# A change to a kernel

A Trainium2 kernel in raw Bass. Each change is traced through the code before it is run; then its result is given, and at the end why.

## The inputs

From the reference program:

~~~python
kernel_name = 'mk_vit_tower_d2_tok_img1024_r4_39a4b9'
~~~

The reference program's inputs, by name, type and shape:

~~~text
x: float32 [32, 3, 96, 96]
L0_tok_W: float32 [256, 768]
L0_tok_b: float32 [256]
L0_attn_wq: float32 [256, 256]
L0_attn_wk: float32 [256, 256]
L0_attn_wv: float32 [256, 256]
L0_attn_wo: float32 [256, 256]
L0_ffn_w1: float32 [1024, 256]
L0_ffn_conv_w: float32 [1024, 1, 3]
L0_ffn_conv_b: float32 [1024]
L0_ffn_w2: float32 [256, 1024]
L1_attn_a_params: float32 [128]
L1_attn_B_w: float32 [256, 256]
L1_attn_C_w: float32 [256, 256]
L1_attn_D: float32 [256]
L1_ffn_W_exp: float32 [256, 1024]
L1_ffn_b_exp: float32 [1024]
L1_ffn_up_weights: float32 [10, 512, 2, 2]
L1_ffn_up_bias: float32 [1024]
L1_ffn_down_weights: float32 [10, 512, 2, 2]
L1_ffn_W_con: float32 [1024, 256]
L1_ffn_b_con: float32 [256]
L1_ffn_down_bias: float32 [256]
~~~

## The kernel

This version passes the check below. Parts that the changes do not touch are left out, as marked.

~~~python
from contextlib import ExitStack
import numpy as np
import concourse.bass as bass
from concourse import mybir
F32 = mybir.dt.float32
BF16 = mybir.dt.bfloat16
I32 = mybir.dt.int32
ALU = mybir.AluOpType
ACT = mybir.ActivationFunctionType
AX_X = mybir.AxisListType.X
P = 128
IMGS, SIDE, PATCH, CH = 32, 96, 16, 3
T = (SIDE // PATCH) ** 2
NTOK = IMGS * T
NT = NTOK // P
D = 256
DC = D // P
IN = PATCH * PATCH * CH
INC = IN // P
H, DK = 16, 16
HID = 1024
HC = HID // P
G = 4
GT = NTOK // G
GI = IMGS // G
# ... lines 26 to 28 left out
ROUND = 1.5 * 2.0**23
EPS = 1e-5
LOGB = 7
# ... lines 32 to 37 stand in the diff
SCALE_BATCHES = [(0, NTOK // 2 // P), (NTOK // 2 // P, 6), (6, NT)]
TILES_AFTER = {4: LN_GROUPS[2], 7: LN_GROUPS[3]}
TRIPLES = [(c, 3 * k, min(3, 8 - 3 * k)) for c in range(2) for k in range(3)]
# ... lines 41 to 44 left out
QKV_ORDER = [(0, 1, 2)] * (G - 1) + [(0, 2, 1)]
FIRST = STEP_QUADS.index(None)
# ... lines 47 to 51 left out
def vit_tower(nc, d, out):
    with ExitStack() as ctx:
        def sb(name, shape, dt=F32):
            return ctx.enter_context(nc.sbuf_tensor(name, shape, dt))
        def sem(name):
            return ctx.enter_context(nc.semaphore(name))
        wide = ctx.enter_context(nc.psum_tensor("wide", [P, 4, 512], F32))
        rows_pair = ctx.enter_context(nc.psum_tensor("rows", [P, 2, 512], F32))
        rows = [rows_pair[:, i, :] for i in range(2)]
        turn = [ctx.enter_context(nc.psum_tensor(f"turn{i}", [P, 512], F32)) for i in range(2)]
        h = sb("h", [P, NT, D])
# ... lines 63 to 75 stand in the diff
            if len(shape) == 1:
                return v
            names = "abcd"[:len(shape)]
            return v.rearrange(f"p ({' '.join(names)}) -> p {' '.join(names)}",
                               **{k: s for k, s in zip(names[1:], shape[1:])})
        x_in = view(region_x, 0, NT, INC, P)
        k2 = view(region_x, 0, DC, 2, NTOK)
        hq = region_x[:, 0:HC * NTOK // 2].bitcast(BF16).rearrange("p (m t) -> p m t", m=HC)
        down_tab = view(region_x, 0, 2032)
        con_a = view(region_x, 2032, HC, D)
        con_b = view(region_x, 2032 + 2048, HC, D)
        qT = view(region_h, 0, DC, NTOK)
        vm = view(region_h, DC * NTOK, DC, IMGS, 3 * T)
        h2 = view(region_h, 0, HC, NTOK)
        xq = region_h[:, (HC - 1) * NTOK:HC * NTOK].bitcast(BF16).rearrange("p (j d) -> p j d", j=NT)
        qk_raw = [view(region_r, 0, DC, GT), view(region_r, 576, DC, GT)]
        qk_swap = [view(region_r, 1152, DC, GT), view(region_r, 4032, DC, GT)]
        qk_cos = [view(region_r, 1728, DC, GT), view(region_r, 2304, DC, GT)]
        k_rot = view(region_r, 2880, DC, GT)
        sm = [view(region_x, DC * 2 * NTOK + H * T * i, H, T) for i in range(2)]
        pr = [view(region_x, DC * 2 * NTOK + H * T * (2 + i), H, T) for i in range(2)]
        u_flat = u[:, :, :].rearrange("p j d -> p (j d)")
        on = [view(u_flat, 256 * i, H, DK) for i in range(2)]
        ptb = [view(u_flat, 512 + 512 * i, 4, P) for i in range(2)]
        pts = [view(u_flat, 1536 + 256 * i, 2, P) for i in range(2)]
        oT = xT
        conv_a = [view(region_r, 576 * i, 2 * GT) for i in range(3)]
        conv_y = [view(region_r, 1728 + 576 * i, 2 * GT) for i in range(3)]
        conv_t = [view(region_r, 3456 + 576 * i, 2 * GT) for i in range(2)]
        ssm_t = [view(region_r, i * 2 * GT, 2, GT) for i in range(6)]
        up_z = view(region_r, 0, HC, D + 2)
        dft = view(region_e, 0, DC, D)
        dft_inv = view(region_e, 512, DC, D)
        b_in = view(region_e, 1024, DC, D)
        c_in = view(region_e, 1536, DC, D)
        up_e = view(region_e, 0, HC, D + 2)
        up_tab = view(region_e, HC * (D + 2), 2032)
        down_u = [view(region_e, 0, 1024), view(region_e, 1024, 512)]
        con_w = view(region_e, 1536, HC, D)
        w_tok = view(region_w, 0, INC, D)
        q4 = view(region_w, 0, DC, P)
        p4 = view(region_w, 256, H, 32)
        pt4 = view(region_w, 768, 4, P)
# ... lines 119 to 121 left out
        w2q = sb("w2q", [P, HC, D], BF16)
        fb = sb("fb", [P, DC, D])
        cf = sb("cf", [P, DC, D])
        w_up = sb("w_up", [P, DC, HID])
# ... lines 126 to 132 left out
        scan_mask = sb("scan_mask", [P, 2 * GT])
# ... lines 134 to 137 left out
        inv_rows = sb("inv_rows", [P, NTOK])
# ... lines 139 to 141 left out
        stat = sb("stat", [P, 2, 6])
        mv = sb("mv", [P, NT, 2])
# ... lines 144 to 150 left out
        q_sc = sb("q_sc", [P, 6, NT])
# ... lines 152 to 154 left out
        cw = sb("cw", [P, HC, 3])
        up_bias = sb("up_bias", [P, HC])
        w1_raw = w_up[:, :, :].rearrange("p c n -> p (c n)")
# ... lines 158 to 164 stand in the diff
            at[0] += n
            return consts[:, at[0] - n:at[0]]
        ident = part(P)
        cos_t, sin_t = part(T), part(T)
        k_mask, v_mask, v4_mask = part(2), part(3), part(4)
        causal, causal4 = part(T), part(32)
        ind3, ind4 = part(8), part(8)
        conv_w = vecs[:, 0:24].rearrange("p (m k) -> p m k", k=3)
        conv_b = vecs[:, 24:32]
        up_b = vecs[:, 32:40]
        x_up = vecs[:, 40:88].rearrange("p (s q r c) -> p s q r c", s=3, q=4, r=2)
        x_down = vecs[:, 88:136].rearrange("p (s q r c) -> p s q r c", s=3, q=4, r=2)
        names = """ld_wtok0 ld_wtok1 ld_wtok2 ld_consts ld_vecs ld_bias ld_qkv ld_w1 ld_w2 ld_ssm ld_wo ld_rows ld_up
            ld_down ld_con st_out
            dve act pool
            tok_ps tok_h ln_mv ln_rstd qk_swapped rope hb_ok ln_x lnq_x ln_ps ln_t qkv_ps qk_raw qk_cos rope_q rope_k v_mask
            sc_ps sc_sm sm_max sm_sub sm_exp vt_ps vt_sb pt_ps pt_sb o_ps o_on ot_ps ot_sb
            q4_ok vbd_ones
            wo_ps wo_h xq_ok xq_ps xq_t f1_ps f1_a f1_y0 f1_y1 f1_y f1_h2 mx_ok mx_ps mx_sc ms_ps ms_sb q_mul
            q2_ok f2_ps f2_h du_ok fb_ps fwd_g scan_ok bwd_a bwd_b spec_ok cf_ps cf_h
            up_ps up_g dn_ps dn_o
            w_sum w_tot w_clip w_ok cw_ok ssm_ps ssm_sb lam_ps lam_sb pow_ok bf_even bf_t bf_ps bf_z bf_mul bf_add bf_zz bf_tr bf_w
            dbf_u dbf_c dbf_ps dbf_w ones_ok mask_ok idb_ok du_in""".split()
        names += [f"ld_x{j}" for j in range(NT)]
        S = {n: sem(n) for n in names}
        count = {n: 0 for n in names}
        def inc(ins, name):
            count[name] += 1
            ins.then_inc(S[name], 1)
            return count[name]
        block = ctx.enter_context(nc.Block())
        def dve_program(dve):
            tt, ts, stt = dve.tensor_tensor, dve.tensor_scalar, dve.scalar_tensor_tensor
            def step(ins):
                dve.wait_ge(S["dve"], inc(ins, "dve"))
            def stats(j):
                step(dve.bn_stats(stat[:, j % 2, :], h[:, j, :]))
                inc(dve.bn_aggr(mv[:, j, :], stat[:, j % 2, :]), "ln_mv")
            def magnitudes(n):
                dve.wait_ge(S[("ld_w1", "ld_w2")[n]], 16)
                inc(dve.tensor_reduce(tiny[:, 2 + n:3 + n], (w1_raw, w2_raw)[n], AX_X, ALU.add, apply_absolute_value=True), "w_sum")
            def weight_scales():
                dve.wait_ge(S["w_tot"], 1)
                step(ts(tiny[:, 4:6], wide[:, 3, 0:2], 1.0 / (HID * D), 1e-5, ALU.mult, ALU.max))
# ... lines 209 to 211 left out
            def clip(n):
                w = (w1_raw, w2_raw)[n]
                step(ts(w, w, tiny[:, 6 + n:7 + n], 1.0, ALU.mult, ALU.min))
                inc(ts(w, w, -1.0, ROUND, ALU.max, ALU.add), "w_clip")
            def eigenvalues():
# ... lines 217 to 219 left out
                n = inc(dve.tensor_copy(om, rows[1][:, 0:1]), "lam_sb")
                dve.wait_ge(S["lam_sb"], n)
                step(tt(om2, om, om, ALU.mult))
                step(ts(den, om2, 1.0, None, ALU.add))
                step(dve.reciprocal(den, den))
                step(ts(neg2, om, -2.0, None, ALU.mult))
                step(ts(om2, om2, -1.0, 1.0, ALU.mult, ALU.add))
                dve.memset(pr_[:, 0:1], 1.0)
                dve.memset(pi_[:, 0:1], 0.0)
                tt(pr_[:, 1:2], om2, den, ALU.mult)
                step(tt(pi_[:, 1:2], neg2, den, ALU.mult))
            def double_powers(m):
# ... lines 232 to 237 left out
                stt(pr_[:, b], pr_[:, a], cm, tiny[:, 16:16 + n], ALU.mult, ALU.subtract)
                step(stt(pi_[:, b], pi_[:, a], cm, tiny[:, 32:32 + n], ALU.mult, ALU.add))
# ... lines 240 to 245 left out
            for j in range(NT):
                dve.wait_ge(S["tok_ps"], j + 1)
                n = inc(tt(h[:, j, :], tok_bank(j), bias_tok[:, :], ALU.add), "tok_h")
                dve.wait_ge(S["tok_h"], n)
                stats(j)
# ... lines 251 to 254 left out
            def softmax(n):
                dst, mask, keys = (sm4[:, :, :], causal4, 32) if n == FIRST else (sm[n % 2], causal, T)
# ... lines 257 to 259 left out
                for c in range(DC):
                    src = wide[:, :, c * 2 * keys:(c + 1) * 2 * keys].rearrange("p r (j k) -> p r j k", j=2)
# ... lines 262 to 295 left out
            def across_up(n):
                stage, k = divmod(n, HC)
                dst, src = ((up_z, up_e), (up_e, up_z), (up_z, up_e))[stage]
# ... lines 299 to 312 left out
            for g in range(G):
                cols = slice(g * GT, (g + 1) * GT)
                for a in range(2):
# ... lines 316 to 318 left out
                    dve.wait_ge(S["qk_raw"], i + 1)
                    if i >= 2:
                        dve.wait_ge(S["rope"], i - 1)
                    n = inc(dve.stream_shuffle(qk_swap[i % 2], qk_raw[i % 2], [x ^ 1 for x in range(32)]), "qk_swapped")
                    dve.wait_ge(S["qk_swapped"], n)
                    step(tt(images(qk_swap[i % 2]), images(qk_swap[i % 2]), sin_t.unsqueeze(1).broadcast_to([P, 2 * GI, T]), ALU.mult))
                    dve.wait_ge(S["qk_cos"], i + 1)
                    if a == 0:
                        inc(tt(qT[:, :, cols], qk_swap[i % 2], qk_cos[i % 2], ALU.add), "rope")
                    else:
                        if g:
                            dve.wait_ge(S["rope_k"], 2 * g)
                        n = inc(tt(k_rot, qk_swap[i % 2], qk_cos[i % 2], ALU.add), "rope")
                        dve.wait_ge(S["rope"], n)
# ... lines 333 to 337 left out
            dve.wait_ge(S["rope"], 2 * G)
# ... lines 339 to 357 left out
            def quantise(g):
                lo, hi = LN_GROUPS[g]
                dve.wait_ge(S["ln_rstd"], G + g + 1)
                for j in range(lo, hi):
                    ins = inc(ts(u[:, j, :], h[:, j, :], mv[:, j, 0:1], rstd[:, j:j + 1], ALU.subtract, ALU.mult), "lnq_x")
                dve.wait_ge(S["lnq_x"], ins)
# ... lines 364 to 379 left out
            def dequantise(n):
                half = n // HC
# ... lines 382 to 384 left out
                if n % HC == 0:
                    dve.wait_ge(S["xq_t"], HALF_TILES[half])
                if n == 0:
                    dve.wait_ge(S["bf_tr"], HC)
                inc(tt(conv_a[n % 3].rearrange("p (q t) -> p q t", q=2), wide[:, 2 * (n % 2):2 * (n % 2) + 2, 0:GT],
                       inv_rows[:, 2 * GT * half:2 * GT * (half + 1)].rearrange("p (q t) -> p q t", q=2), ALU.mult), "f1_a")
            def convolve(n):
# ... lines 392 to 394 left out
                if n in DVE_TAPS:
                    dve.wait_ge(S["f1_y0"], n + 1)
                    step(stt(y[:, :, 1:T], a[:, :, 0:T - 1], cw[:, m, 0:1], y[:, :, 1:T], ALU.mult, ALU.add))
                else:
                    dve.wait_ge(S["f1_y1"], pool_taps_before(n) + 1)
                inc(stt(y[:, :, 0:T - 1], a[:, :, 1:T], cw[:, m, 2:3], y[:, :, 0:T - 1], ALU.mult, ALU.add), "f1_y")
            def largest(batch, piece=0, pieces=1):
                lo, hi = (0, NTOK // 2) if batch == 0 else (max(NTOK // 2, SCALE_BATCHES[batch][0] * P), SCALE_BATCHES[batch][1] * P)
                lo, hi = lo + (hi - lo) * piece // pieces, lo + (hi - lo) * (piece + 1) // pieces
                dve.wait_ge(S["f1_h2"], HC if batch == 0 else 2 * HC)
                ins = dve.tensor_reduce(inv_rows[:, lo:hi], h2[:, :, lo:hi].rearrange("p m t -> p t m"), AX_X, ALU.max,
                                         apply_absolute_value=True)
                if piece == pieces - 1:
                    inc(ins, "mx_ok")
            def token_scales(batch):
                lo, hi = SCALE_BATCHES[batch]
                dve.wait_ge(S["mx_ps"], batch + 1)
                n = hi - lo
                step(dve.tensor_reduce(q_sc[:, 0, lo:hi], turn[0][:, 0:n * P].rearrange("p (j t) -> p j t", j=n), AX_X, ALU.max))
                step(ts(q_sc[:, 5, lo:hi], q_sc[:, 0, lo:hi], 1e-5, 1.0 / 127.0, ALU.max, ALU.mult))
                inc(dve.reciprocal(q_sc[:, 4, lo:hi], q_sc[:, 5, lo:hi]), "mx_sc")
                step(ts(q_sc[:, 1, lo:hi], q_sc[:, 5, lo:hi], tiny[:, 5:6], None, ALU.mult))
            def quantise_hidden(j):
                tile = slice(j * P, j * P + P)
                if j in POOL_TILES:
                    dve.wait_ge(S["q_mul"], POOL_TILES.index(j) + 1)
                else:
                    dve.wait_ge(S["ms_sb"], 1 + [lo <= j < hi for lo, hi in SCALE_BATCHES].index(True))
                    if j >= 2:
                        dve.wait_ge(S["q2_ok"], j - 1)
                    step(tt(q_tmp[j % 2], h2[:, :, tile], inv_rows[:, tile].unsqueeze(1).broadcast_to([P, HC, P]), ALU.mult))
# ... lines 426 to 432 stand in the diff
            dequantise(1)
            for n in range(2 * HC):
# ... lines 435 to 439 left out
                if HC <= n < HC + 3:
                    largest(0, n - HC, 3)
                if n == HC + 4:
# ... lines 443 to 470 stand in the diff
                if g >= 2:
                    dve.wait_ge(S["spec_ok"], g - 1)
                tt(t0.rearrange("p c (i t) -> p c i t", t=T), b.rearrange("p c (i t) -> p c i t", t=T),
                   powers[:, 0, :].unsqueeze(1).unsqueeze(1).broadcast_to([P, 2, GI, T]), ALU.mult)
                tt(ph(t1[:, 0]), ph(b[:, 1]), powered(powers_d[:, 0, :], GI), ALU.mult)
                n = inc(tt(ph(t1[:, 1]), ph(b[:, 0]), powered(powers_d[:, 1, :], GI), ALU.mult), "fwd_g")
                dve.wait_ge(S["fwd_g"], n)
                step(tt(t0, t0, t1, ALU.add))
                if g >= 2:
                    dve.wait_ge(S["bwd_b"], g - 1)
                n = inc(dve.tensor_tensor_scan(t2.rearrange("p c t -> p (c t)"), scan_mask[:, :],
                                               t0.rearrange("p c t -> p (c t)"), 0.0, ALU.mult, ALU.add), "scan_ok")
                dve.wait_ge(S["scan_ok"], n)
                inc(tt(t0.rearrange("p c (i t) -> p c i t", t=T), t2.rearrange("p c (i t) -> p c i t", t=T),
                       powers[:, 0, :].unsqueeze(1).unsqueeze(1).broadcast_to([P, 2, GI, T]), ALU.mult), "bwd_a")
            def rotate_forth(g):
# ... lines 487 to 494 stand in the diff
            def add_states(lo, hi):
# ... lines 496 to 513 stand in the diff
            dve.wait_ge(S["ld_con"], 16)
            for n, (dst, src) in enumerate(((con_b, con_a), (con_a, con_b), (con_b, con_a))):
                ins = across(LOGB + 2 - n, dst, src, lambda q, r, c: x_down[:, 2 - n, q, c, r:r + 1])
# ... lines 517 to 520 left out
            for j in range(NT):
                dve.wait_ge(S["dn_ps"], j + 1)
                dve.wait_ge(S["hb_ok"], j + 1)
                inc(tt(u[:, j, :], rows[j % 2][:, 0:D], h[:, j, :], ALU.add), "dn_o")
        block.vector(dve_program)
        @block.sync
        def _(sp):
            def load_x(*tiles):
                for j in tiles:
                    sp.dma_start(x_in[:, j], d["x"][j].rearrange("p (k t) -> p k t", k=INC)).then_inc(S[f"ld_x{j}"], 16)
            load_x(0)
            for i in range(3):
                src = d["w_tok"].rearrange("p (k n) -> p k n", k=INC)[:, 2 * i:2 * i + 2, :]
                sp.dma_start(w_tok[:, 2 * i:2 * i + 2, :], src).then_inc(S[f"ld_wtok{i}"], 16)
# ... lines 535 to 556 left out
            for s in range(LOGB):
                n = 16 << s
                q, lo = P >> s, 1 << s
                src = d[f"up{s}"].unsqueeze(1).broadcast_to([q, lo, n])
                sp.dma_start(up_tab[:, at_f:at_f + n], src).then_inc(S["ld_up"], 16)
                at_f += n
            sp.wait_ge(S["f2_ps"], NT)
            sp.dma_start(con_a, d["w_con"].rearrange("p (b n) -> p b n", b=HC)).then_inc(S["ld_con"], 16)
            at_f = 0
            for s in range(LOGB - 1, -1, -1):
                n = 16 << (LOGB - 1 - s)
                hi, q = P >> (s + 1), 2 << s
                src = d[f"down{s}"].unsqueeze(0).broadcast_to([hi, q, n])
                sp.dma_start(down_tab[:, at_f:at_f + n], src).then_inc(S["ld_down"], 16)
# ... lines 571 to 576 left out
        def _(pe):
            mm = pe.matmul
            def ln_transposes(s, wait_free):
                for j in range(NT):
                    n = max(s - 1, 0) * NT + j
                    pe.wait_ge(S["ln_x"], n + 1)
                    if n >= 2:
                        pe.wait_ge(S["ln_t"], n - 1)
                    for c in range(DC):
                        ins = pe.transpose(turn[n % 2][:, c * P:c * P + P], u[:, j, c * P:c * P + P], ident)
                    inc(ins, "ln_ps")
                    yield j
            for j in range(NT):
                pe.wait_ge(S[f"ld_x{j}"], 16)
                if j >= 4:
                    pe.wait_ge(S["tok_h"], j - 3)
# ... lines 593 to 611 left out
            pe.wait_ge(S["tok_h"], NT)
            inc(mm(rows[1][:, 0:1], sines[0:P - 1, :], tiny[0:P - 1, 0:1], start=True, stop=True), "lam_ps")
            pe.wait_ge(S["ld_consts"], 16)
            tr = ln_transposes(0, None)
            done = 0
# ... lines 617 to 621 left out
            for g in range(G):
                pe.wait_ge(S["ln_t"], done)
                for a in QKV_ORDER[g]:
# ... lines 625 to 630 left out
                    elif a < 2:
                        pe.wait_ge(S["qk_raw"], 2 * g + a - 1)
                    else:
                        pe.wait_ge(S["v_mask"], g)
                    for c in range(DC):
                        bank = wide[:, 2 * a + c, 0:GT] if a < 2 else rows[c][:, 0:GT]
# ... lines 637 to 641 left out
            def scores(n):
# ... lines 643 to 645 left out
                else:
                    pe.wait_ge(S["rope_k"], 2 * (4 * quad // GI + 1))
                if n == 0:
                    pe.wait_ge(S["qk_raw"], 2 * G)
                else:
                    pe.wait_ge(S["sc_sm"], 2 * n)
                for c in range(DC):
                    for r in range(4):
                        strip = slice(32 * r, 32 * r + 32)
                        for i in range(4):
# ... lines 656 to 660 left out
                            else:
                                t0 = (4 * quad + i) * T
# ... lines 663 to 665 left out
            def value_turn(n, c):
                pe.wait_ge(S["v_mask"], G)
# ... lines 668 to 754 left out
            for b in range(HC):
# ... lines 756 to 759 left out
                for c in range(DC):
                    ins = pe.transpose(rows[b % 2][:, c * P:c * P + P], up_z[:, b, c * P:c * P + P], ident)
# ... lines 762 to 764 left out
            def input_turn(lo, hi):
                for j in range(lo, hi):
# ... lines 767 to 772 left out
                    inc(mm(turn[j % 2][:, 256:256 + P], q_sc[:, 3, j:j + 1].broadcast_to([P, P]), ident, start=True, stop=True), "xq_ps")
            def expand(n):
                half, m = divmod(n, HC)
                pe.wait_ge(S["xq_t"], HALF_TILES[half])
# ... lines 777 to 781 left out
                for q in range(2):
                    g = 2 * half + q
                    for k in range(DC):
                        ins = mm(wide[:, 2 * (n % 2) + q, 0:GT], w1q[:, k, m * P:m * P + P], xTb[:, k, g * GT:(g + 1) * GT],
                                 start=k == 0, stop=k == DC - 1)
                inc(ins, "f1_ps")
            def magnitude_turn(batch):
                lo, hi = SCALE_BATCHES[batch]
# ... lines 790 to 794 left out
                for j in range(lo, hi):
                    ins = pe.transpose(turn[0][:, (j - lo) * P:(j - lo + 1) * P], inv_rows[:, j * P:j * P + P], ident)
                inc(ins, "mx_ps")
            def scale_rows(batch):
                lo, hi = SCALE_BATCHES[batch]
# ... lines 800 to 802 left out
                for j in range(lo, hi):
                    ins = mm(turn[1][:, (j - lo) * P:(j - lo + 1) * P], q_sc[:, 4, j:j + 1].broadcast_to([P, P]), ident,
                             start=True, stop=True)
# ... lines 806 to 817 stand in the diff
                if n in TILES_AFTER:
                    input_turn(*TILES_AFTER[n])
                expand(n)
# ... lines 821 to 824 left out
            project(0)
            project(1)
            project(2)
            magnitude_turn(1)
            project(3)
            scale_rows(1)
# ... lines 831 to 840 stand in the diff
                nonlocal done
                while done < TILES_OF_GROUP[g]:
                    next(tr)
# ... lines 844 to 869 stand in the diff
                    pe.wait_ge(S["dbf_c"], 1)
                    pe.wait_ge(S["cf_h"], NT)
                if b >= 2:
                    pe.wait_ge(S["dbf_w"], b - 1)
# ... lines 874 to 904 stand in the diff
                    ins = mm(rows[j % 2][:, 0:D], h2[:, m, j * P:j * P + P], con_w[:, m, :], start=m == 0, stop=m == HC - 1)
                inc(ins, "dn_ps")
        @block.scalar
# ... lines 908 to 914 stand in the diff
                    n = max(s - 1, 0) * NT + j
                    act.wait_ge(S["ln_ps"], n + 1)
                    inc(act.activation(xT[:, :, j * P:j * P + P], turn[n % 2][:, 0:D].rearrange("p (c t) -> p c t", c=DC), ACT.Copy), "ln_t")
                    yield j
            def ternary(n):
                w, wq = ((w1_raw, w1q[:, :, :]), (w2_raw, w2q[:, :, :]))[n]
                act.wait_ge(S["w_clip"], n + 1)
                inc(act.activation(wq.rearrange("p a b -> p (a b)"), w, ACT.Identity, bias=neg_round[:, :]), "w_ok")
            act.wait_ge(S["pool"], 4)
            act.activation(warm[:, :], warm[:, :], ACT.Exp)
            for g in range(G - 1):
                normalise(0, g)
            for c in range(DC):
                act.wait_ge(S["ssm_ps"], 2 * (c + 1))
                inc(act.activation(fb[:, c, :], wide[:, c, 0:D], ACT.Copy), "ssm_sb")
            for c in range(DC):
                act.wait_ge(S["ssm_ps"], 4 + 2 * (c + 1))
                inc(act.activation(cf[:, c, :], wide[:, 2 + c, 0:D], ACT.Copy), "ssm_sb")
            normalise(0, G - 1)
            tr = ln_evacuate(0)
            done = n = 0
            while done < TILES_OF_GROUP[0]:
                next(tr)
                done += 1
            for g in range(G):
                for a in QKV_ORDER[g]:
                    while a == 2 and g + 1 < G and done < TILES_OF_GROUP[g + 1]:
                        next(tr)
                        done += 1
                    act.wait_ge(S["qkv_ps"], n + 1)
                    if a < 2:
                        i = 2 * g + a
                        if i >= 2:
                            act.wait_ge(S["qk_cos"], i - 1)
                            act.wait_ge(S["qk_swapped"], i - 1)
                        inc(act.activation(qk_raw[i % 2], wide[:, 2 * a:2 * a + 2, 0:GT], ACT.Copy), "qk_raw")
                        if g == 0 and a == 0:
                            ternary(0)
                    else:
                        v4 = rows_pair[:, :, 0:GT].rearrange("p c (i t) -> p c i t", t=T)
# ... lines 955 to 992 left out
            def out_evacuate(n):
                act.wait_ge(S["ot_ps"], n + 1)
                quad = STEP_QUADS[n]
                if quad is None:
                    dst = oT[:, :, :].rearrange("p c (i t) -> p c i t", t=T)[:, :, :, 0:Q0]
                else:
                    dst = oT[:, :, 4 * quad * T:4 * (quad + 1) * T].rearrange("p c (i t) -> p c i t", t=T)[:, :, :, Q0:T]
# ... lines 1000 to 1017 left out
            for b in range(HC):
                act.wait_ge(S["bf_tr"], b + 1)
                inc(act.activation(w_up[:, :, b * P:b * P + P], rows[b % 2][:, 0:D].rearrange("p (c t) -> p c t", c=DC), ACT.Copy), "bf_w")
            def taps(n):
# ... lines 1022 to 1026 left out
                ins = act.activation(conv_y[n % 3], conv_a[n % 3], ACT.Identity, bias=conv_b[:, m:m + 1], scale=cw[:, m, 1:2])
# ... lines 1028 to 1033 left out
            def silu(n):
                half, m = divmod(n, HC)
                act.wait_ge(S["f1_y"], n + 1)
                inc(act.activation(h2[:, m, 2 * GT * half:2 * GT * (half + 1)], conv_y[n % 3], ACT.Silu), "f1_h2")
            def input_evacuate(lo, hi):
                for j in range(lo, hi):
# ... lines 1040 to 1044 left out
            def scale_evacuate(batch):
                lo, hi = SCALE_BATCHES[batch]
                act.wait_ge(S["ms_ps"], batch + 1)
                inc(act.activation(inv_rows[:, lo * P:hi * P], turn[1][:, 0:(hi - lo) * P], ACT.Copy), "ms_sb")
            input_evacuate(0, HALF_TILES[0])
# ... lines 1050 to 1056 left out
                silu(n)
                if n == HC + 5:
                    scale_evacuate(0)
# ... lines 1060 to 1093 stand in the diff
        def _(pool):
            inc(pool.memset(ones[:, :], 1.0), "ones_ok")
            inc(pool.memset(half_neg[:, :], -0.5), "pool")
# ... lines 1097 to 1105 left out
                return pool.tensor_copy(v[:, :, :, 16], ind.unsqueeze(1).broadcast_to([P, 8, 8]))
            inc(indicators(vbd[0], ind3), "vbd_ones")
            inc(indicators(vbd[1], ind3), "vbd_ones")
# ... lines 1109 to 1115 stand in the diff
                    pool.wait_ge(S["pool"], n)
                    ins = pool.tensor_tensor(rstd[:, lo:hi], rs[:, 0, lo:hi], half_neg[:, lo:hi], ALU.pow)
                    if s != 1:
                        n = inc(ins, "pool")
                        pool.wait_ge(S["pool"], n)
                        ins = pool.tensor_tensor(shift[:, lo:hi], rs[:, 1, lo:hi], rstd[:, lo:hi], ALU.mult)
                    inc(ins, "ln_rstd")
            deviations(0)
            for i in range(2 * G):
                pool.wait_ge(S["qk_raw"], i + 1)
                if i >= 2:
                    pool.wait_ge(S["rope"], i - 1)
                inc(pool.tensor_tensor(qk_cos[i % 2].rearrange("p c (i t) -> p (c i) t", t=T),
                                       qk_raw[i % 2].rearrange("p c (i t) -> p (c i) t", t=T),
                                       cos_t.unsqueeze(1).broadcast_to([P, 2 * GI, T]), ALU.mult), "qk_cos")
# ... lines 1131 to 1133 left out
            pool.wait_ge(S["rope"], 2 * G)
            pool.wait_ge(S["rope_k"], 2 * G)
# ... lines 1136 to 1138 left out
            for stage, (dst, src) in enumerate(((up_z, up_e), (up_e, up_z), (up_z, up_e))):
                if stage:
                    pool.wait_ge(S["bf_add"], HC * stage)
                for q, (a, b) in enumerate(pair_blocks(LOGB + stage)):
                    for r, o in enumerate((a, b)):
                        inc(pool.tensor_tensor(dst[:, o, :], src[:, b, :], x_up[:, stage, q, r, 1:2].broadcast_to([P, D + 2]), ALU.mult), "bf_mul")
            pool.wait_ge(S["ld_rows"], 48)
            inc(pool.tensor_tensor(con_bias[:, 0, :], con_bias[:, 0, :], con_bias[:, 1, :], ALU.add), "pool")
            deviations(1)
            for n in range(2 * HC):
                if n in DVE_TAPS:
                    continue
# ... lines 1151 to 1178 stand in the diff
def chunked(w):
    k, n = w.shape
    return np.ascontiguousarray(w.reshape(k // P, P, n).transpose(1, 0, 2).reshape(P, -1))
# ... lines 1182 to 1214 left out
def lay_out(i):
    a = {k: np.asarray(v) for k, v in i.items()}
    n = SIDE // PATCH
    x = a["x"].reshape(IMGS, CH, n, PATCH, n, PATCH).transpose(0, 2, 4, 3, 5, 1).reshape(NT, P, INC, P)
    consts, dft, inverse, sines = shape_constants()
    out = {
        "x": x.transpose(0, 3, 2, 1).reshape(NT, P, INC * P),
# ... lines 1222 to 1262 left out
~~~

## The check

Each version is built for the chip and then run in the instruction-level simulator with its race detector on. The run must end, and the outputs must be finite and agree with the reference within bounds. A version can fail by a data race, a semaphore race, a deadlock, NaN or inf, wrong values, a read of memory that it has not written, or a refusal by the build. The simulator fills memory that was never written with NaN and refuses most reads of bytes that still belong to an earlier tile.

## Change 1, to the kernel above

~~~diff
--- before.py
+++ after.py
@@ -32,6 +32,8 @@
 TILES_OF_GROUP = [-(-GT * (g + 1) // P) for g in range(G)]
 LN_GROUPS = [(0 if g == 0 else TILES_OF_GROUP[g - 1], TILES_OF_GROUP[g]) for g in range(G)]
 HALF_TILES = [TILES_OF_GROUP[1], NT]
+UP_PARTS = [(0, NTOK // 2 // P * P), (NTOK // 2 // P * P, NTOK)]
+UP_GROUPS = [(0, 4), (4, 6), (6, NT)]
 STATE_TILES = [(GT * g // P, GT * (g + 1) // P) for g in range(G)]
 DVE_TAPS = (1, 3, 5, 7)
 POOL_TILES = [5, 7]
@@ -63,13 +65,24 @@
         u = sb("u", [P, NT, D])
         xT = sb("xT", [P, DC, NTOK])
         xTb = xT[:, 0, :].bitcast(BF16).rearrange("p (c t) -> p c t", c=DC)
+        def projection_bank(j):
+            return rows[j % 2 if j < 5 else 0][:, 0:D]
+        def frequency_banks(g):
+            return wide[:, 2:4, 0:GT] if g else wide[:, 0:2, 0:GT]
+        def up_banks(n):
+            if n < HC:
+                return [wide[:, n % 2, 0:UP_PARTS[0][1]]]
+            size = (UP_PARTS[1][1] - UP_PARTS[1][0]) // 2
+            return [wide[:, 2 * (n % 2) + q, 0:size] for q in range(2)]
+        def state_bank(j):
+            return rows[j % 2 if j >= 4 else 1][:, 0:D]
         def tok_bank(j):
             return (*rows, *turn)[j % 4][:, 0:D]
         region_x = sb("region_x", [P, NT * INC * P])
         region_h = sb("region_h", [P, HC * NTOK])
         region_r = sb("region_r", [P, 4608])
         region_e = sb("region_e", [P, 4096])
-        region_w = sb("region_w", [P, INC * D])
+        region_w = sb("region_w", [P, HC * P + NTOK])
         def view(region, start, *shape):
             n = int(np.prod(shape))
             v = region[:, start:start + n]
@@ -158,7 +171,7 @@
         w2_raw = view(region_e, 2048, 2048)
         w_qkv_flat = w_qkv[:, :, :, :].rearrange("p a k n -> p (a k n)")
         q_tmp = [view(region_w, 0, HC, P), view(w_qkv_flat, 0, HC, P)]
-        spec = [region_w[:, 0:NTOK], w_qkv_flat[:, 0:NTOK]]
+        spec = [region_r[:, 6 * 2 * GT:6 * 2 * GT + NTOK], view(region_w, HC * P, NTOK)]
         up_t = [inv_rows[:, 0:1024], sm4[:, :, :].rearrange("p h k -> p (h k)")]
         at = [0]
         def part(n):
@@ -426,7 +439,7 @@
                 inc(ts(hq[:, :, tile], q_tmp[j % 2], ROUND, ROUND, ALU.add, ALU.subtract), "q2_ok")
             def add_projection(j):
                 dve.wait_ge(S["f2_ps"], j + 1)
-                n = inc(stt(h[:, j, :], rows[j % 2][:, 0:D], q_sc[:, 1, j:j + 1], h[:, j, :], ALU.mult, ALU.add), "f2_h")
+                n = inc(stt(h[:, j, :], projection_bank(j), q_sc[:, 1, j:j + 1], h[:, j, :], ALU.mult, ALU.add), "f2_h")
                 dve.wait_ge(S["f2_h"], n)
                 stats(j)
             dequantise(0)
@@ -443,28 +456,13 @@
                     token_scales(0)
                 if n >= HC + 6:
                     quantise_hidden(n - HC - 6)
-            quantise_hidden(2)
-            largest(1)
-            quantise_hidden(3)
-            add_projection(0)
-            add_projection(1)
-            largest(2)
-            add_projection(2)
-            add_projection(3)
-            token_scales(1)
-            quantise_hidden(4)
-            token_scales(2)
-            for j in range(5, NT):
-                quantise_hidden(j)
-                add_projection(j - 1)
-            add_projection(NT - 1)
             def powered(ap, table):
                 return ap.unsqueeze(1).broadcast_to([P, table, T])
             def ph(ap):
                 return ap.rearrange("p (i t) -> p i t", t=T)
             def rotate_back(g):
                 t0, t1, t2 = ssm_t[3 * (g % 2):3 * (g % 2) + 3]
-                b = wide[:, 2 * (g % 2):2 * (g % 2) + 2, 0:GT]
+                b = frequency_banks(g)
                 dve.wait_ge(S["fb_ps"], g + 1)
                 if g == 0:
                     dve.wait_ge(S["f1_h2"], 2 * HC)
@@ -487,8 +485,6 @@
                 t0, t1, t2 = ssm_t[3 * (g % 2):3 * (g % 2) + 3]
                 dve.wait_ge(S["bwd_a"], g + 1)
                 dve.wait_ge(S["bwd_b"], g + 1)
-                if g == 0:
-                    dve.wait_ge(S["q2_ok"], NT)
                 for c in range(2):
                     ins = tt(spec[c][:, g * GT:(g + 1) * GT], t0[:, c], t1[:, c], ALU.add)
                 inc(ins, "spec_ok")
@@ -496,18 +492,40 @@
                 for j in range(lo, hi):
                     dve.wait_ge(S["cf_ps"], j + 1)
                     dve.wait_ge(S["du_ok"], j + 1)
-                    n = inc(tt(h[:, j, :], rows[j % 2][:, 0:D], h[:, j, :], ALU.add), "cf_h")
+                    n = inc(tt(h[:, j, :], state_bank(j), h[:, j, :], ALU.add), "cf_h")
                     dve.wait_ge(S["cf_h"], n)
                     stats(j)
+            quantise_hidden(2)
+            largest(1)
+            quantise_hidden(3)
+            add_projection(0)
+            add_projection(1)
+            largest(2)
+            add_projection(2)
+            add_projection(3)
+            token_scales(1)
+            quantise_hidden(4)
+            token_scales(2)
+            quantise_hidden(5)
+            add_projection(4)
+            quantise_hidden(6)
+            add_projection(5)
             rotate_back(0)
             rotate_back(1)
-            for g in range(G):
-                rotate_forth(g)
-                if g + 2 < G:
-                    rotate_back(g + 2)
-                if g:
-                    add_states(*STATE_TILES[g - 1])
-            add_states(*STATE_TILES[G - 1])
+            rotate_forth(0)
+            quantise_hidden(7)
+            add_projection(6)
+            rotate_forth(1)
+            quantise_hidden(8)
+            add_projection(7)
+            add_states(0, 2)
+            add_projection(8)
+            add_states(2, 4)
+            rotate_back(2)
+            rotate_back(3)
+            rotate_forth(2)
+            rotate_forth(3)
+            add_states(4, NT)
             dve.wait_ge(S["ld_down"], 16 * LOGB)
             dve.wait_ge(S["bf_tr"], HC)
             inc(paths(down_u, down_tab, False), "dbf_u")
@@ -806,12 +824,14 @@
                 inc(ins, "ms_ps")
             def project(j):
                 pe.wait_ge(S["q2_ok"], j + 1)
-                if j >= 2:
+                if j >= 5:
+                    pe.wait_ge(S["f2_h"], j)
+                elif j >= 2:
                     pe.wait_ge(S["f2_h"], j - 1)
                 if j == 0:
                     pe.wait_ge(S["bf_w"], HC)
                 for m in range(HC):
-                    ins = mm(rows[j % 2][:, 0:D], hq[:, m, j * P:j * P + P], w2q[:, m, :], start=m == 0, stop=m == HC - 1)
+                    ins = mm(projection_bank(j), hq[:, m, j * P:j * P + P], w2q[:, m, :], start=m == 0, stop=m == HC - 1)
                 inc(ins, "f2_ps")
             input_turn(0, HALF_TILES[0])
             for n in range(2 * HC):
@@ -831,10 +851,8 @@
             magnitude_turn(2)
             project(4)
             scale_rows(2)
-            for j in range(5, NT):
-                project(j)
+            project(5)
             pe.wait_ge(S["ms_sb"], len(SCALE_BATCHES))
-            pe.wait_ge(S["f2_h"], NT)
             tr = ln_transposes(2, None)
             done = 0
             def freq(g):
@@ -844,26 +862,36 @@
                     done += 1
                 pe.wait_ge(S["ln_t"], NT + done)
                 if g >= 2:
-                    pe.wait_ge(S["fwd_g"], g - 1)
+                    pe.wait_ge(S["fwd_g"], g)
                 for c in range(2):
                     for k in range(DC):
-                        ins = mm(wide[:, 2 * (g % 2) + c, 0:GT], fb[:, k, c * P:c * P + P], xT[:, k, g * GT:(g + 1) * GT],
+                        ins = mm(frequency_banks(g)[:, c, :], fb[:, k, c * P:c * P + P], xT[:, k, g * GT:(g + 1) * GT],
                                  start=k == 0, stop=k == DC - 1)
                 inc(ins, "fb_ps")
             def states(lo, hi):
                 for j in range(lo, hi):
                     pe.wait_ge(S["spec_ok"], -(-P * (j + 1) // GT))
-                    if j >= 2:
-                        pe.wait_ge(S["cf_h"], j - 1)
+                    if j < 4:
+                        pe.wait_ge(S["f2_h"], 4)
+                        if j:
+                            pe.wait_ge(S["cf_h"], j)
+                    else:
+                        pe.wait_ge(S["f2_h"], NT)
+                        pe.wait_ge(S["cf_h"], max(4, j - 1))
                     for c in range(2):
-                        ins = mm(rows[j % 2][:, 0:D], spec[c][:, j * P:j * P + P], cf[:, c, :], start=c == 0, stop=c == 1)
+                        ins = mm(state_bank(j), spec[c][:, j * P:j * P + P], cf[:, c, :], start=c == 0, stop=c == 1)
                     inc(ins, "cf_ps")
             freq(0)
+            project(6)
             freq(1)
-            for g in range(2, G):
-                freq(g)
-                states(*STATE_TILES[g - 2])
-            states(*STATE_TILES[2])
+            project(7)
+            states(0, 2)
+            project(8)
+            states(2, 4)
+            freq(2)
+            while done < NT:
+                next(tr)
+                done += 1
             def butterfly_down(b):
                 if b == 0:
                     pe.wait_ge(S["dbf_u"], 1)
@@ -874,31 +902,42 @@
                 inc(mm(rows[b % 2][:, 0:D], down_u[0][:, b * P:b * P + P], con_b[:, b, :], start=True, stop=True), "dbf_ps")
             tr = ln_transposes(3, None)
             done = 0
-            for half in range(2):
-                while done < HALF_TILES[half]:
+            for part, (t0, t1) in enumerate(UP_PARTS):
+                while done < t1 // P:
                     next(tr)
                     done += 1
                 pe.wait_ge(S["ln_t"], 2 * NT + done)
                 for m in range(HC):
-                    n = half * HC + m
-                    if n >= 2:
+                    n = part * HC + m
+                    if n < 2:
+                        pe.wait_ge(S["fwd_g"], 1)
+                    elif part == 0:
                         pe.wait_ge(S["up_g"], n - 1)
+                    elif m == 0:
+                        pe.wait_ge(S["up_g"], HC)
+                    elif m == 1:
+                        pe.wait_ge(S["fwd_g"], G)
                     else:
-                        pe.wait_ge(S["fwd_g"], G)
-                    for q in range(2):
-                        g = 2 * half + q
+                        pe.wait_ge(S["up_g"], n - 1)
+                    banks = up_banks(n)
+                    size = (t1 - t0) // len(banks)
+                    for q, bank in enumerate(banks):
                         for k in range(DC):
-                            ins = mm(wide[:, 2 * (n % 2) + q, 0:GT], w_up[:, k, m * P:m * P + P], xT[:, k, g * GT:(g + 1) * GT],
+                            ins = mm(bank, w_up[:, k, m * P:m * P + P], xT[:, k, t0 + q * size:t0 + (q + 1) * size],
                                      start=k == 0, stop=k == DC - 1)
                     inc(ins, "up_ps")
-                    if half == 0 and m < 3:
-                        states(STATE_TILES[3][0] + m, STATE_TILES[3][0] + m + 1)
-                    if half == 1 and m >= 4:
+                    if n == 1:
+                        freq(3)
+                    if n == 5:
+                        states(4, 6)
+                    if n == 7:
+                        states(6, NT)
+                    if part == 1 and m >= 4:
                         butterfly_down(2 * (m - 4))
                         butterfly_down(2 * (m - 4) + 1)
             pe.wait_ge(S["dbf_w"], HC)
             for j in range(NT):
-                pe.wait_ge(S["up_g"], HC if (j + 1) * P <= 2 * GT else 2 * HC)
+                pe.wait_ge(S["up_g"], HC if j < UP_PARTS[0][1] // P else 2 * HC)
                 if j >= 2:
                     pe.wait_ge(S["dn_o"], j - 1)
                 for m in range(HC):
@@ -908,7 +947,7 @@
         def _(act):
             def normalise(s, g):
                 act.wait_ge(S["ln_rstd"], s * G + g + 1)
-                for j in range(*LN_GROUPS[g]):
+                for j in range(*(UP_GROUPS if s == 3 else LN_GROUPS)[g]):
                     inc(act.activation(u[:, j, :], h[:, j, :], ACT.Identity, bias=shift[:, j:j + 1], scale=rstd[:, j:j + 1]), "ln_x")
             def ln_evacuate(s):
                 for j in range(NT):
@@ -1060,34 +1099,35 @@
             scale_evacuate(1)
             scale_evacuate(2)
             tr = ln_evacuate(2)
+            normalise(2, 0)
             for g in range(G):
-                normalise(2, g)
-                if g:
-                    for _ in range(*LN_GROUPS[g - 1]):
-                        next(tr)
-            for _ in range(*LN_GROUPS[G - 1]):
-                next(tr)
+                if g == 0:
+                    normalise(2, 1)
+                elif g > 1:
+                    normalise(2, g)
+                for _ in range(*LN_GROUPS[g]):
+                    next(tr)
             tr = ln_evacuate(3)
             normalise(3, 0)
-            normalise(3, 1)
             done = 0
-            for half in range(2):
-                while done < HALF_TILES[half]:
-                    if done == 0:
-                        act.wait_ge(S["fb_ps"], G)
+            for part, (t0, t1) in enumerate(UP_PARTS):
+                while done < t1 // P:
                     next(tr)
                     done += 1
                 for m in range(HC):
-                    n = half * HC + m
+                    n = part * HC + m
                     act.wait_ge(S["up_ps"], n + 1)
-                    if n == 0:
-                        act.wait_ge(S["f2_ps"], NT)
                     act.wait_ge(S["bf_zz"], 1)
-                    inc(act.activation(h2[:, m, 2 * GT * half:2 * GT * (half + 1)].rearrange("p (q t) -> p q t", q=2),
-                                       wide[:, 2 * (n % 2):2 * (n % 2) + 2, 0:GT], ACT.Gelu, bias=up_bias[:, m:m + 1]), "up_g")
-                    if half == 0 and m in (4, 5):
-                        normalise(3, m - 2)
-                    for b in range(2 * (m - 4), 2 * (m - 4) + 2) if half == 1 and m >= 4 else ():
+                    if part == 0:
+                        dst, src = h2[:, m, t0:t1], up_banks(n)[0]
+                    else:
+                        size = (t1 - t0) // 2
+                        dst = h2[:, m, t0:t1].rearrange("p (q t) -> p q t", q=2)
+                        src = wide[:, 2 * (n % 2):2 * (n % 2) + 2, 0:size]
+                    inc(act.activation(dst, src, ACT.Gelu, bias=up_bias[:, m:m + 1]), "up_g")
+                    if n in (6, 7):
+                        normalise(3, n - 5)
+                    for b in range(2 * (m - 4), 2 * (m - 4) + 2) if part == 1 and m >= 4 else ():
                         act.wait_ge(S["dbf_ps"], b + 1)
                         inc(act.activation(con_w[:, b, :], rows[b % 2][:, 0:D], ACT.Copy), "dbf_w")
         @block.gpsimd
@@ -1109,7 +1149,7 @@
             inc(indicators(vbd4, ind4), "vbd_ones")
             def deviations(s, groups=range(G)):
                 for g in groups:
-                    lo, hi = LN_GROUPS[g]
+                    lo, hi = (UP_GROUPS if s == 3 else LN_GROUPS)[g]
                     pool.wait_ge(S["ln_mv"], s * NT + hi)
                     pool.tensor_scalar(rs[:, 1, lo:hi], mv[:, lo:hi, 0], -1.0, None, ALU.mult)
                     n = inc(pool.tensor_scalar(rs[:, 0, lo:hi], mv[:, lo:hi, 1], EPS, None, ALU.add), "pool")
@@ -1151,28 +1191,39 @@
                 y = conv_y[n % 3].rearrange("p (i t) -> p i t", t=T)[:, :, 1:T]
                 pool.wait_ge(S["f1_y0"], n + 1)
                 inc(pool.tensor_tensor(y, y, conv_t[pool_taps_before(n) % 2].rearrange("p (i t) -> p i t", t=T)[:, :, 0:T - 1], ALU.add), "f1_y1")
-            for j in POOL_TILES:
+            def scale_hidden(j):
                 tile = slice(j * P, j * P + P)
                 pool.wait_ge(S["ms_sb"], 1 + [lo <= j < hi for lo, hi in SCALE_BATCHES].index(True))
                 pool.wait_ge(S["q2_ok"], j - 1)
                 inc(pool.tensor_tensor(q_tmp[j % 2], h2[:, :, tile], inv_rows[:, tile].unsqueeze(1).broadcast_to([P, HC, P]),
                                        ALU.mult), "q_mul")
-                if j == POOL_TILES[0]:
-                    deviations(2, [0])
-            deviations(2, range(1, G))
             def ph(ap):
                 return ap.rearrange("p (i t) -> p i t", t=T)
-            for g in range(G):
-                for j in range(*LN_GROUPS[g]):
+            def skip_term(lo, hi):
+                for j in range(lo, hi):
                     pool.wait_ge(S["ln_x"], NT + j + 1)
                     n = inc(pool.tensor_tensor(skip[:, j % 2, :], u[:, j, :], d_row[:, :], ALU.mult), "du_in")
                     pool.wait_ge(S["du_in"], n)
                     inc(pool.tensor_tensor(h[:, j, :], h[:, j, :], skip[:, j % 2, :], ALU.add), "du_ok")
+            def rotate_forth(g):
                 t0, t1, t2 = ssm_t[3 * (g % 2):3 * (g % 2) + 3]
                 pool.wait_ge(S["scan_ok"], g + 1)
                 pool.tensor_tensor(ph(t1[:, 0]), ph(t2[:, 1]), powers_d[:, 1, :].unsqueeze(1).broadcast_to([P, GI, T]), ALU.mult)
                 inc(pool.tensor_tensor(ph(t1[:, 1]), ph(t2[:, 0]), powers_d[:, 0, :].unsqueeze(1).broadcast_to([P, GI, T]), ALU.mult), "bwd_b")
-            deviations(3)
+            scale_hidden(POOL_TILES[0])
+            deviations(2, [0, 1])
+            scale_hidden(POOL_TILES[1])
+            rotate_forth(0)
+            skip_term(0, 2)
+            rotate_forth(1)
+            skip_term(2, 5)
+            deviations(2, [2, 3])
+            deviations(3, [0])
+            skip_term(5, 7)
+            rotate_forth(2)
+            skip_term(7, NT)
+            rotate_forth(3)
+            deviations(3, [1, 2])
             for j in range(NT):
                 pool.wait_ge(S["ln_x"], 2 * NT + j + 1)
                 inc(pool.tensor_tensor(h[:, j, :], h[:, j, :], con_bias[:, 0, :], ALU.add), "hb_ok")
~~~

### Trace

1. Hunks in order, with NTOK=1152, NT=9, GT=288, G=4, HC=8.
   - Constants: UP_PARTS = (0,512),(512,1152); UP_GROUPS = (0,4),(4,6),(6,9). LN_GROUPS stays (0,3),(3,5),(5,7),(7,9).
   - Bank helpers: projections in `rows` (j≥5 in rows[0]), states 0-3 in rows[1], freq(0) in wide 0-1, freq(1..3) in wide 2-3. region_w grows from 1536 to 2176 words.
   - `spec` moves to region_r[3456:4608] and region_w[1024:2176].
   - DVE: `add_projection` and `add_states` take the new banks; the wait `q2_ok` ≥ NT goes; the calls are interleaved anew.
   - PE: `project`, `freq`, `states` and the up matmuls get new waits and a new order.
   - ACT: the order of normalise and evacuate changes, the waits `fb_ps` ≥ G and `f2_ps` ≥ NT go, and Gelu runs over the new parts.
   - Pool: one loop becomes `scale_hidden`, `skip_term`, `rotate_forth` and split `deviations`.

2. Does the new `spec` fit, and is it free? 6*2*288 = 3456, plus 1152 is 4608, the exact end of region_r. The older occupants there are conv_t, whose last readers feed `f1_y`, and rotate_back(0) waits `f1_h2` ≥ 16. region_w[1024:] lies past q_tmp[0] (0:1024), so a later quantise does not touch spec[1]. That accounts for the removed `q2_ok` wait. The region grows by 2560 bytes; many allocations are left out, so no total can be formed.

3. Do projections and states collide in `rows`? project(5) writes rows[0] and waits `f2_h` ≥ 5, so projection 4 has been read. project(6), (7), (8) wait 6, 7, 8. states(0) writes rows[1] after `f2_h` ≥ 4, when projection 3 has been read; states(1) waits `cf_h` ≥ 1. states(4) goes to rows[0] behind `f2_h` ≥ 9 and `cf_h` ≥ 4; states(5) goes to rows[1] behind `cf_h` ≥ 4. Each reuse has its reader's increment.

4. And `wide`? freq(2) rewrites banks 2-3 after `fwd_g` ≥ 2, the last read of rotate_back(1); freq(3) waits `fwd_g` ≥ 3. Up n=0 and n=1 use banks 0 and 1 after `fwd_g` ≥ 1. n=8 uses banks 0-1 after `up_g` ≥ 8; n=9 uses banks 2-3 after `fwd_g` ≥ 4. An output of 512 fp32 columns is one bank, and 320 fits.

5. Does the removed `fb_ps` ≥ G wait expose xT? Evacuations for part 0 write columns 0:512. freq(0) and freq(1) read 0:576, and PE issues them before the later transposes; the Trainium skill's TensorE page says matmuls complete in program order, so `ln_ps` covers them. freq(2) and freq(3) read from 576 up. Part 1 evacuations follow `up_ps` increments past freq(3) at n=1.

6. Does the removed `f2_ps` ≥ NT wait expose h2? Gelu n=0 writes h2[:,0,0:512]. ACT reached it through normalise(3,0), hence `ln_rstd` ≥ 13, hence DVE statistics issued after quantise_hidden(8). The DVE product has a completed step, and the Pool product is covered by `q_mul`. The old readers are finished.

7. Can the new interleaving hang at its first turns? DVE rotate_back(1) needs freq(1), which follows project(6); that needs `q2_ok` ≥ 7 and `f2_h` ≥ 6, both given before rotate_back(0). rotate_forth(1) needs Pool's second `bwd_b`, behind skip_term(0,2), which needs ln_x from deviations(2,[0,1]). project(7) needs `q2_ok` 8 and `f2_h` 7. project(8) needs `q2_ok` 9 and `f2_h` 8, both given before add_states(0,2). No cycle appears.

8. Counted semaphores now have to survive the mixture. `stats(j)` increments `ln_mv` for both projections and states, and `deviations` waits `ln_mv` ≥ s*NT + hi. Before, all nine projection statistics (19..27) preceded the nine state statistics (28..36). The new DVE order gives:
   - projections 0-7: counts 19-26;
   - add_states(0,2): counts 27 and 28;
   - add_projection(8): count 29;
   - add_states(2,4): counts 30 and 31; add_states(4,9): counts 32-36.

9. Which waits does that shift? deviations(2,[0,1]) waits 21 and 23, projections 0-2 and 0-4: right. deviations(2,[2]) waits 25, projections through 6: right. deviations(2,[3]) has lo,hi = 7,9 and waits 18+9 = 27. Count 27 is now state tile 0's `bn_aggr`, while mv[:,8,:] is written for this layer only at count 29. Group 3 then executes `pool.tensor_scalar(rs[:, 1, lo:hi], mv[:, lo:hi, 0], ...)`, which reads mv of tile 8.

10. Does another line order that read after count 29? Pool's preceding work is skip_term(2,5), waiting `ln_x` ≥ 14, and rotate_forth(1), waiting `scan_ok` ≥ 2. Both depend on rstd groups 0-1 and rotate_back(1), none on projection 8. In the other direction, add_projection(8) waits `f2_ps` ≥ 9 and its own `f2_h`; project(8) waits on DVE's `q2_ok` and `f2_h`. The DVE waits on `du_ok` ≥ 1 and 2 and `bwd_b` ≥ 2 precede Pool's group 3. So Pool's read of mv[:,8] and DVE's `bn_aggr` write of it are ordered neither way. If the read comes early, it also takes the preceding norm's statistics for tile 8.

11. Is this rather a semaphore race? All `ln_mv` increments come from DVE, whose queue is strict FIFO, so the meaning of 27 is fixed; it names the wrong tile. The unordered pair is on memory. The other shifted waits: deviations(3,[0]) waits 31, exactly states 0-3; 33 and 36 cover states 4-5 and 6-8.

12. Forecast: banks, xT, h2 and spec close, and no hang shows ahead of this point. The conflict on mv[:,8,:] between Pool's group-3 deviations and DVE's projection-8 statistics is unordered on every schedule, whichever access comes first. Wrong values depend on timing, so the race detector should report first.

Verdict before the run: it fails with a data race (chance of passing: 4 in 100).

### Result

The version failed with a data race.

~~~text
RaceCondition: Single-core race (core 0)
WRITE(mv) without proper synchronization with prior op READ(mv) which is Pool instruction #118, but this WRITE is only synchronized with Pool instructions through #107.
Prior Instruction I-3415 :  PL TensorScalarPtr wait:S[ln_mv]>=27 out=[dt.float32@rs_set+16:[[36, 128], [1, 2]]] in=[dt.float32@mv_set+14:[[18, 128], [2, 2]], -1] op0=AluOpType.mult reverse0=False op1=AluOpType.bypass reverse1=False apply_transpose=False is_tensor_scalar_addr=False is_scalar_tensor_tensor=False is_tensor_tensor_scan=False negate_second_output=False 
Current Instruction I-811 : DVE BNStatsAggregate wait:S[dve]>=120 out=[dt.float32@mv_set+16:[[18, 128], [1, 2]]] in=[dt.float32@stat_set:[[12, 128], [1, 6]]]  update:S[ln_mv]++1
~~~

## Trying a fix

Steps 8 to 10 found this: Pool's `S[ln_mv]>=27` read starts at `mv_set+14`, tile 7, and extends over tile 8; DVE's `BNStatsAggregate` writes `mv_set+16`, tile 8. DVE knows Pool only through #107, not #118. That one wait must demand 29; the other printed `ln_mv` waits count correctly.

~~~diff
--- before.py
+++ after.py
@@ -1151,5 +1151,5 @@
                 for g in groups:
                     lo, hi = (UP_GROUPS if s == 3 else LN_GROUPS)[g]
-                    pool.wait_ge(S["ln_mv"], s * NT + hi)
+                    pool.wait_ge(S["ln_mv"], s * NT + hi + (2 if s == 2 and hi == NT else 0))
                     pool.tensor_scalar(rs[:, 1, lo:hi], mv[:, lo:hi, 0], -1.0, None, ALU.mult)
                     n = inc(pool.tensor_scalar(rs[:, 0, lo:hi], mv[:, lo:hi, 1], EPS, None, ALU.add), "pool")
~~~

At 29, projection 8's statistics are complete before Pool reads tiles 7 and 8. Pool has already supplied `bwd_b` 2 and `du_ok` 5, so DVE can pass add_states(0, 2) and add_projection(8) without Pool's group 3; no cycle appears. The later threshold of 31 still matches states 0 to 3. The remaining risk is a second fault hidden behind this one in the reordered `spec`, `wide` or left-out code. Chance of passing: 80 in 100.

The patched version deadlocked.

~~~text
DeadlockException: Deadlock detected!
simulate(): machine quiescent with 17 timeline(s) still parked — deadlock:
  core 0 I-1034: parked on SemWait { wait: SyncWait { sync_type: semaphore, id: 183, ant_name: Some("dn_o"), wait_mode: sem_ge_imm, wait_value: Some(1), wait_reg: None }, receive_overhead_ns: 0 }
  core 0 I-2439: parked on SemWait { wait: SyncWait { sync_type: semaphore, id: 126, ant_name: Some("ln_x"), wait_mode: sem_ge_imm, wait_value: Some(23), wait_reg: None }, receive_overhead_ns: 12 }
  core 0 I-3143: parked on SemWait { wait: SyncWait { sync_type: semaphore, id: 180, ant_name: Some("up_ps"), wait_mode: sem_ge_imm, wait_value: Some(3), wait_reg: None }, receive_overhead_ns: 4 }
  core 0 I-3448: parked on SemWait { wait: SyncWait { sync_type: semaphore, id: 174, ant_name: Some("scan_ok"), wait_mode: sem_ge_imm, wait_value: Some(4), wait_reg: None }, receive_overhead_ns: 35 }
[cut]
~~~

### A second try, on top of the first

The first fault is gone, and another that it hid now shows; its cause held. The message, cut after four waits, has `ln_x` at 23, `up_ps` at 3 and `scan_ok` at 4. Change 1 put `freq(3)` after up matmul 1, where `tr` is already `ln_transposes(3, None)` and `done` is 4. Its loop runs to TILES_OF_GROUP[3] = 9, so PE asks for `ln_x` 2*9 + 4 + 1 = 23. ACT gives that in `normalise(3, 1)`, after Gelu 6, but stands at n=2 on `up_ps` 3, which PE owes. Without `fb_ps` 4, DVE cannot give Pool `scan_ok` 4. All nine layer-2 transposes follow `freq(2)`, so `freq(3)` must pull none, and its wait must name 9 + 9, not NT + `done`. Moving the call would undo the order intended.

~~~diff
--- before.py
+++ after.py
@@ -858,8 +858,8 @@
             def freq(g):
                 nonlocal done
-                while done < TILES_OF_GROUP[g]:
+                while g + 1 < G and done < TILES_OF_GROUP[g]:
                     next(tr)
                     done += 1
-                pe.wait_ge(S["ln_t"], NT + done)
+                pe.wait_ge(S["ln_t"], NT + TILES_OF_GROUP[g])
                 if g >= 2:
                     pe.wait_ge(S["fwd_g"], g)
~~~

For groups 0 to 2 the waits stay 12, 14 and 16; group 3 waits 18, already reached. Then `fb_ps` 4 releases rotate_back(3), and up matmul 2 needs only `up_g` 1, so the cycle opens. `freq(3)` reads columns 864 to 1152, untouched by layer-3 tiles 0 to 3, and tile 4 is transposed at its proper place. Later code now runs for the first time in this order, so a third fault in left-out parts remains possible. Chance of passing: 83 in 100.

The patched version passed the check.

The run confirms both repairs in the simulator; the patched version was not run on a chip. They cure both faults and keep the change's order; the second try's two changed lines ran only together. The 29 is tied to DVE's call order.

- First try: "must demand 29": a separate counter would also do. "no cycle appears" holds for the new wait alone; elsewhere `freq(3)` already closed one.
- Second: "All nine layer-2 transposes follow `freq(2)`": seven precede its matmuls, two follow. "its wait must name 9 + 9" is too strict: PE has waited for `ln_t` 22 before up matmul 0, so NT + `done` = 13 would be met as well, and `freq(3)`'s data is covered either way. By the printed lines the loop's guard alone opens the cycle.

## Why change 1 failed

The deciding rule comes from the code: a counted wait names a tile only while increments keep their order. `add_projection` and `add_states` both end in `stats(j)`. Before the change, all nine projection statistics came before the first state statistic, so `s * NT + hi` named the right tile.

The second rule is that a closure reads the variable as bound when it is called. `freq` takes `tr` and `done` from the PE program. Before the change, its four calls all stood above `tr = ln_transposes(3, None)`; now `freq(3)` stands below it, so its loop pulls stage-3 transposes, whose `ln_x` ACT can give only after more up matmuls.

A chip is harmed by the race too. The Trainium skill's architecture page calls unsynchronised access a real hazard, and an early read normalises tile 8 with old statistics.

The trace in hindsight. The forecast of the race was right. Steps 8 and 9 decided it, and the message shows step 10's unordered pair in the read-first order.

Step 12's "no hang shows ahead of this point" limits itself to what comes before the race. Step 7's "No cycle appears." holds for the first turns that it asks about, not for the whole version: no step checked `freq(3)` for a hang. The first try's run, with the race gone, reached that deadlock. In the patched version `freq(3)` pulls no transpose, so `tr` and `done` stay with the stage-3 loop.

Step 2's conv_t reader is printed, Pool's `f1_y1` line; that no other line reads conv_t, and the space total that step 2 leaves open, rest on left-out lines. Step 2's list of older occupants is also short: `qk_swap[1]` held region_r[4032:4608], and `w_tok` and `pt4` reach past word 1024 of region_w; their uses are partly in left-out lines. Step 1's "one loop" on Pool is two in the diff: the `POOL_TILES` loop and the loop over `G`.

To carry over. When a reorder interleaves two streams that increment one counted semaphore, recount which tile each wait value names. When a call moves below a rebinding of a variable that its closure reads, trace the call with the new binding.
